# A change to a kernel

A Trainium2 kernel in raw Bass. Each change is traced through the code before it is run; then its result is given, and at the end why.

## The inputs

From the reference program:

~~~python
kernel_name = 'mk_adaln_ffn_d2_seqx_r8_b6c822'
~~~

The reference program's inputs, by name, type and shape:

~~~text
x: float32 [8, 256, 128]
cond_64: float32 [8, 64]
mask_BxS_bf1: bool [8, 256]
L0_cond_g_norm: float32 [128]
L0_cond_Wq: float32 [128, 1024]
L0_cond_Wkv: float32 [128, 128]
L0_cond_q_scale: float32 [64]
L0_cond_k_scale: float32 [64]
L0_cond_null_attn_bias: float32 [16]
L0_cond_w0: float32 [1, 128]
L0_cond_b0: float32 [128]
L0_cond_g0: float32 [128]
L0_cond_w1: float32 [128, 128]
L0_cond_b1: float32 [128]
L0_cond_g1: float32 [128]
L0_cond_w2: float32 [128, 16]
L0_cond_b2: float32 [16]
L0_cond_Wout: float32 [1024, 128]
L0_cond_g_out: float32 [128]
L0_ffn_Wr: float32 [128, 8]
L0_ffn_rb: float32 [8]
L0_ffn_W1: float32 [8, 128, 256]
L0_ffn_W2: float32 [8, 256, 128]
L0_ffn_W3: float32 [8, 128, 256]
L0_ffn_Ws1: float32 [128, 256]
L0_ffn_Ws2: float32 [256, 128]
L0_ffn_Ws3: float32 [128, 256]
L1_cond_wt: float32 [8, 128]
L1_cond_wg: float32 [8, 64]
L1_cond_w_gate: float32 [8, 128, 64]
L1_cond_w_up: float32 [8, 128, 64]
L1_cond_w_down: float32 [8, 64, 128]
L1_cond_sw_gate: float32 [128, 128]
L1_cond_sw_up: float32 [128, 128]
L1_cond_sw_down: float32 [128, 128]
L1_ffn_attn_mask: bool [512, 512]
L1_ffn_Wg: float32 [128, 16]
L1_ffn_Wq: float32 [16, 128, 64]
L1_ffn_bq: float32 [16, 64]
L1_ffn_Wkv: float32 [16, 128, 128]
L1_ffn_bkv: float32 [16, 128]
L1_ffn_Wo: float32 [16, 64, 128]
L1_ffn_bo: float32 [128]
L1_ffn_ln_g: float32 [128]
L1_ffn_ln_b: float32 [128]
~~~

## The kernel

This version passes the check below. Parts that the changes do not touch are left out, as marked.

~~~python
from contextlib import ExitStack
import concourse.bass as bass
from concourse import mybir
F32 = mybir.dt.float32
F32R = mybir.dt.float32r
I32 = mybir.dt.int32
BF16 = mybir.dt.bfloat16
U8 = mybir.dt.uint8
ALU = mybir.AluOpType
ACT = mybir.ActivationFunctionType
AX = mybir.AxisListType.X
P = 128
B, S, D = 8, 256, 128
T = S // P
HEADS, DH = 16, 64
PAIRS = HEADS // 2
GROUPS = HEADS // 4
HALF = HEADS // 2
E = 8
HID = 256
HC = HID // P
# ... lines 22 to 41 left out
NROWS = sum(n for _, n in ROWS)
# ... lines 43 to 47 left out
KT = S + 2
SB1, SB0 = 0, KT
SW = KT + P + 2
# ... lines 51 to 57 left out
LEAD = 3
# ... lines 59 to 62 left out
QROUNDS = 5
# ... lines 64 to 66 left out
def offsets(parts):
    at, out = 0, {}
# ... lines 69 to 72 left out
def parts(b):
    return {"att": 0 <= b < B, "pre": b < B - 1, "moe": 1 <= b <= B, "tail": b >= 2}
# ... lines 75 to 81 left out
        return sum(len(m_order(parts(i))) for i in range(-1, b))
    return b * len(M_ALL) + sum(len(m_order(parts(i))) for i in (-1, 0)) - len(M_ALL)
def m_use(name, b, has):
    return m_first(b) + m_order(has).index(name)
def d_use(name, m):
    return m * ND + D_ALL.index(name)
def each_reversed(ap):
    return bass.AP(ap.tensor, ap.offset + P - 1, [list(ap.ap[0]), [P, ap.free_size() // P], [-1, P]])
def wait(eng, sem, value):
    if isinstance(value, int) and value <= 0:
        return
    eng.wait_ge(sem, value)
class Steps:
    def __init__(self, eng, sem, per):
        self.eng, self.sem, self.per = eng, sem, per
    def start(self, b):
        self.b, self.k = b, 0
    def link(self, ins):
        self.k += 1
        ins.then_inc(self.sem, 1)
        self.eng.wait_ge(self.sem, self.b * self.per + self.k)
    def end(self):
        assert self.k == self.per, (self.k, self.per)
def build(nc, x_in, mask_in, split_in, down_in, rows_in, krows_in, cols_in, mats_in, sel_dram, rel_dram, out):
    with ExitStack() as ctx:
        def sb(name, shape, dt=F32):
            return ctx.enter_context(nc.sbuf_tensor(name, shape, dt))
        def sem(name):
            return ctx.enter_context(nc.semaphore(name))
        def bank(name):
            return ctx.enter_context(nc.psum_tensor(name, [P, 512], F32))
        bank_s = [bank("bank_s0"), bank("bank_s1")]
        bank_pt = bank("bank_pt")
        bank_pv = bank("bank_pv")
        bank_m = bank("bank_m")
# ... lines 117 to 122 left out
        bias_b = sb("bias_b", [P, HEADS, SW])
        mask_u8 = sb("mask_u8", [P, B, S], U8)
        mask_row, idle = sb("mask_row", [P, SW]), sb("idle", [P, HEADS + 2])
# ... lines 126 to 128 left out
        kscale = sb("kscale", [P, 1])
        cond_logit = sb("cond_logit", [P, B * E])
        null_out = sb("null_out", [P, D])
        xn = sb("xn", [P, T, D])
        xnT_hi, xnT_lo = sb("xnT_hi", [P, S], F32R), sb("xnT_lo", [P, S], F32R)
        q_raw = sb("q_raw", [P, T, HEADS * DH])
# ... lines 135 to 149 stand in the diff
        y_stat, y_mv = sb("y_stat", [P, T, 6]), sb("y_mv", [P, T, 2])
        y_var, y_rstd = sb("y_var", [P, T]), sb("y_rstd", [P, T])
        yT_hi, yT_lo = sb("yT_hi", [P, S], F32R), sb("yT_lo", [P, S], F32R)
        act_g = sb("act_g", [P, 512])
# ... lines 154 to 161 left out
        o_stat, o_mv = sb("o_stat", [P, T, 6]), sb("o_mv", [P, T, 2])
        o_var, o_rstd = sb("o_var", [P, T]), sb("o_rstd", [P, T])
        norm, resid = sb("norm", [P, T, D]), sb("resid", [P, T, D])
        rows = oT[:].rearrange("p a s -> p (a s)")[:, 0:NROWS]
# ... lines 166 to 172 stand in the diff
        hT = acc[:].rearrange("p t d -> p (t d)")
        rel = prob[0:HEADS, 3, 0:REL]
        nv_rep, nk_sq, nk_scale = yn[:, 0, :], acc[:, 0, :], acc[:, 1, 0:1]
        so, do, ro, ko, mo = offsets(SPLIT), offsets(DOWN), offsets(ROWS), offsets(KROWS), offsets(MATS)
        def piece(c):
            return HEAD + c * PIECE, min(HEAD + (c + 1) * PIECE, NSPLIT)
        def hi(name, a=0, n=None):
            at, size = so[name]
            return w_hi[:, at + a:at + a + (size if n is None else n)]
        def lo(name, a=0, n=None):
            at, size = so[name]
            return w_lo[:, at + a:at + a + (size if n is None else n)]
        def dn(name, i):
            return down[:, do[name][0] + i * D:do[name][0] + (i + 1) * D]
        def row(name):
            return rows[:, ro[name][0]:ro[name][0] + ro[name][1]]
# ... lines 189 to 194 left out
        ident = mat("ident")
        sel_in = probT[0:E].rearrange("p a s -> p (a s)")[:, 0:E // 2 * P]
        def mask_bias(engine, h):
            engine.tensor_tensor(bias_b[:, h, SB1:SB1 + S + 1], bias_all[:, h, :], mask_row[:, SB1:SB1 + S + 1], ALU.add)
            return engine.tensor_tensor(bias_b[:, h, SB0:SB0 + P + 1], bias_all[:, h, P:S + 1],
                                        mask_row[:, SB0:SB0 + P + 1], ALU.add)
        ld_small, ld_mats, ld_krows, ld_x0, ld_x = (sem(n) for n in ("ld_small", "ld_mats", "ld_krows", "ld_x0", "ld_x"))
        ld_mask, ld_down, ld_head = sem("ld_mask"), sem("ld_down"), sem("ld_head")
        ld_sel, ld_null = sem("ld_sel"), sem("ld_null")
        ld_piece = [sem(f"ld_piece{c}") for c in range(PIECES)]
        rel_stored, out_stored = sem("rel_stored"), sem("out_stored")
        bias_loaded = [sem(f"bias_loaded{g}") for g in range(GROUPS)]
        hi_split, lo_split = sem("hi_split"), sem("lo_split")
        head_hi, head_lo, sel_ready = sem("head_hi"), sem("head_lo"), sem("sel_ready")
        net_pe, net_act, net_dve, rel_ready = sem("net_pe"), sem("net_act"), sem("net_dve"), sem("rel_ready")
        set_pe, set_dve = sem("set_pe"), sem("set_dve")
        steps_norm, steps_route, steps_last = (sem(n) for n in ("steps_norm", "steps_route", "steps_last"))
        set_var, set_root = sem("set_var"), sem("set_root")
        steps_pre = sem("steps_pre")
        y_guarded, y_rooted, o_guarded, o_rooted = (sem(n) for n in ("y_guarded", "y_rooted", "o_guarded", "o_rooted"))
        sum_ready = sem("sum_ready")
# ... lines 216 to 223 stand in the diff
        r_stored, r_loaded, o_scaled = sem("r_stored"), sem("r_loaded"), sem("o_scaled")
        yn_ready = sem("yn_ready")
        g_full, act_ready, g_read = sem("g_full"), sem("act_ready"), sem("g_read")
        u_full, u_read = sem("u_full"), sem("u_read")
        w_hi_ready = sem("w_hi_ready")
        diff_ready, tanh_ready, w_ready = sem("diff_ready"), sem("tanh_ready"), sem("w_ready")
        resid_ready, norm_ready = sem("resid_ready"), sem("norm_ready")
        gain_ready, out_ready = sem("gain_ready"), sem("out_ready")
# ... lines 232 to 236 left out
        KT_ZEROED, NK_COLUMNS, NV_COPIED, COND_COPIED0, COND_COPIED1, LOGIT, SET = range(1, 8)
        @block.sync
        def _(sp):
            def spread_sums(i, b):
                n = 2 * b + i
                sp.wait_ge(m_free, m_use(f"RT{i}", b, parts(b)) + 1)
                wait(sp, r_loaded, 32 * n)
                if n == 0:
                    for g in range(GROUPS):
                        sp.wait_ge(bias_loaded[g], 16)
# ... lines 247 to 254 stand in the diff
                                 src).then_inc(r_loaded, 16)
            sp.dma_start(cols[:], cols_in).then_inc(ld_small, 16)
            net = ro["nk"][0]
            sp.dma_start(rows[:, 0:net], rows_in[0:net].partition_broadcast(P)).then_inc(ld_small, 16)
            x_v = x_in.rearrange("b (t p) d -> p (b t) d", p=P)
            sp.dma_start(x_sb[:, 0:T, :], x_v[:, 0:T, :]).then_inc(ld_x0, 16)
            sp.dma_start(mats[:], mats_in).then_inc(ld_mats, 16)
            sp.dma_start(stage_head, split_in[:, 0:HEAD]).then_inc(ld_head, 16)
            sp.dma_start(rows[:, net:NROWS], rows_in[net:NROWS].partition_broadcast(P)).then_inc(ld_null, 16)
            sp.dma_start(sel_in, sel_dram).then_inc(ld_sel, 16)
            sp.dma_start(mask_u8[:], mask_in.partition_broadcast(P)).then_inc(ld_mask, 16)
            sp.dma_start(krows[:], krows_in.partition_broadcast(P)).then_inc(ld_krows, 16)
            sp.dma_start(x_sb[:, T:B * T, :], x_v[:, T:B * T, :]).then_inc(ld_x, 16)
            sp.wait_ge(rel_ready, 1)
            sp.dma_start(rel_dram, rel).then_inc(rel_stored, 16)
            sp.wait_ge(rel_stored, 16)
            for g in range(GROUPS):
                band = bass.AP(rel_dram.tensor, 4 * g * REL, [[1, P], [REL, 4], [1, S]])
                sp.dma_start(bias_all[:, 4 * g:4 * g + 4, 0:S], band).then_inc(bias_loaded[g], 16)
            sp.dma_start(down[:], down_in).then_inc(ld_down, 16)
            for c in range(PIECES):
                if c >= 2:
                    sp.wait_ge(lo_split, c - 1)
                a, b = piece(c)
                sp.dma_start(stage[c % 2][:, 0:b - a], split_in[:, a:b]).then_inc(ld_piece[c], 16)
# ... lines 280 to 282 left out
            def store(m):
                sp.wait_ge(out_ready, m + 1)
                sp.dma_start(out_v[m], norm[:]).then_inc(out_stored, 16)
# ... lines 286 to 291 left out
            sp.wait_ge(out_stored, 16 * B)
        @block.tensor
        def _(pe):
            def split3(dst, a_hi, a_lo, b_hi, b_lo):
                nc.tensor.matmul(dst, a_hi, b_hi, start=True, stop=False)
                nc.tensor.matmul(dst, a_lo, b_hi, start=False, stop=False)
                return nc.tensor.matmul(dst, a_hi, b_lo, start=False, stop=True)
            def take_m(name, b, has):
                wait(pe, m_free, m_use(name, b, has))
# ... lines 301 to 321 stand in the diff
                wait(pe, pt_copied, n)
                p = prob[:, h % 4, :]
                nc.tensor.transpose(bank_pt[:, 0:P], p[:, SB0:SB0 + P], ident)
                nc.tensor.transpose(bank_pt[:, P:2 * P], p[:, SB1:SB1 + P], ident)
                nc.tensor.transpose(bank_pt[:, 2 * P:3 * P], p[:, SB1 + P:SB1 + 2 * P], ident).then_inc(pt_full, 1)
            def values(g, b):
                n = b * PAIRS + g
                pe.wait_ge(pt_copied, 2 * n + 2)
                if g == 0:
                    pe.wait_ge(val_ready, b + 1)
                wait(pe, o_copied, n)
                first, second = (probT[:, (2 * g + j) % 4, :] for j in range(2))
                low, high = bank_pv[0:DH, 0:S], bank_pv[DH:P, 0:S]
                nc.tensor.matmul(low, val[:, 0, :], first[:, 0:S], start=True, stop=False)
                nc.tensor.matmul(high, val[:, 0, :], second[:, 0:S], start=True, stop=False)
                nc.tensor.matmul(low[:, P:S], val[:, 1, :], first[:, S:S + P], start=False, stop=True)
                nc.tensor.matmul(high[:, P:S], val[:, 1, :], second[:, S:S + P], start=False,
                                 stop=True).then_inc(pv_done, 1)
            def sums_transpose(i, b, has):
                take_m(f"RT{i}", b, has)
                pe.wait_ge(sum_ready, 2 * b + i + 1)
                nc.tensor.transpose(bank_m[0:T * HALF, 0:P], r_sum[:, i],
                                    ident).then_inc(m_full, 1)
            def out_projection(b, has):
                take_m("WO", b, has)
                pe.wait_ge(o_scaled, 2 * b)
                for t in range(T):
                    for j in range(PAIRS):
                        mm = nc.tensor.matmul(bank_m[:, t * D:(t + 1) * D], oT[:, j, t * P:(t + 1) * P], dn("wout", j),
                                              start=(j == 0), stop=(j == PAIRS - 1))
                mm.then_inc(m_full, 1)
            def x_transposes(b, has):
                take_m("XT", b, has)
                pe.wait_ge(xn_ready, b + 2)
                for t in range(T):
                    mm = nc.tensor.transpose(bank_m[:, t * P:(t + 1) * P], xn[:, t, :], ident)
                mm.then_inc(m_full, 1)
            def q_round(r, b, has):
                take_m(f"Q{r}", b, has)
                t, c = r // 2, r % 2 * 512
                split3(bank_m[:], xnT_hi[:, t * P:(t + 1) * P], xnT_lo[:, t * P:(t + 1) * P],
                       hi("wq", c, 512), lo("wq", c, 512)).then_inc(m_full, 1)
            def kv_round(b, has):
                take_m("KV", b, has)
                for t in range(T):
                    mm = split3(bank_m[:, t * P:(t + 1) * P], xnT_hi[:, t * P:(t + 1) * P],
                                xnT_lo[:, t * P:(t + 1) * P], hi("wkv"), lo("wkv"))
                mm.then_inc(m_full, 1)
            def k_transposes(b, has):
                take_m("KT", b, has)
                pe.wait_ge(kn_ready, b + 2)
                for t in range(T):
                    mm = nc.tensor.transpose(bank_m[:, t * P:(t + 1) * P], kn[:, t, :], ident)
                mm.then_inc(m_full, 1)
            def take_d(name, m):
                wait(pe, d_free, d_use(name, m))
            def tok_transposes(name, src, ready, m):
# ... lines 379 to 381 left out
                for t in range(T):
                    mm = nc.tensor.transpose(bank_d[:, t * P:(t + 1) * P], src[:, t, :], ident)
                mm.then_inc(d_full, 1)
            def logits(name, weight, m):
                take_d(name, m)
                for t in range(T):
                    mm = split3(bank_d[:, t * E:(t + 1) * E], yT_hi[:, t * P:(t + 1) * P],
                                yT_lo[:, t * P:(t + 1) * P], hi(weight), lo(weight))
                mm.then_inc(d_full, 1)
            def gate_up(k, m):
                if k < X0:
                    parts = [(("w3", "w1"), (k * HC + c) * P) for c in range(HC)]
                else:
                    pairs = {X0: [X1 - 1], X0 + 1: [0, 1], X0 + 2: [2, 3]}[k]
                    parts = [(("mg", "mu"), j * P) for j in pairs]
                for side, (dst, read, full) in enumerate(((bank_g, g_read, g_full), (bank_u, u_read, u_full))):
                    wait(pe, read, m * NGU + k)
                    for c, (names, at) in enumerate(parts):
                        mm = split3(dst[:, c * S:(c + 1) * S], hi(names[side], at, P), lo(names[side], at, P),
                                    yT_hi[:], yT_lo[:])
                    mm.then_inc(full, 1)
            def expert_down(e, m):
                take_d(f"D{e}", m)
                pe.wait_ge(u_read, m * NGU + e + 1)
                for t in range(T):
                    for c in range(HC):
                        h0 = (e % 2) * 512 + c * S + t * P
                        mm = nc.tensor.matmul(bank_d[:, t * D:(t + 1) * D], hid[:, h0:h0 + P], dn("w2", e * HC + c),
                                              start=(c == 0), stop=(c == HC - 1))
                mm.then_inc(d_full, 1)
            def weight_transposes(m):
                take_d("WT", m)
                pe.wait_ge(w_ready, 2 * m + 2)
                for t in range(T):
                    mm = nc.tensor.transpose(bank_d[0:E, t * P:(t + 1) * P], w_tok[:, t, :], ident)
                mm.then_inc(d_full, 1)
            def weight_rows(r, m):
                take_d(f"WB{r}", m)
                for j in range(2):
                    dst, pair = bank_d[:, j * S:(j + 1) * S], sel[:, (2 * r + j) * P:(2 * r + j + 1) * P]
                    nc.tensor.matmul(dst, pair, wT_hi[:], start=True, stop=False)
                    mm = nc.tensor.matmul(dst, pair, wT_lo[:], start=False, stop=True)
                mm.then_inc(d_full, 1)
            def layer1_down(m):
                take_d("DOWN", m)
                for t in range(T):
                    for j in range(X1):
                        mm = nc.tensor.matmul(bank_d[:, t * D:(t + 1) * D], hid[:, j * S + t * P:j * S + (t + 1) * P],
                                              dn("wd", j), start=(j == 0), stop=(j == X1 - 1))
                mm.then_inc(d_full, 1)
            def turn(b, has):
                att, pre, moe, tail = (has[n] for n in ("att", "pre", "moe", "tail"))
                m, m1 = b - 1, b - 2
                for h in range(HEADS):
# ... lines 436 to 446 stand in the diff
                        k_transposes(b, has)
                    if isinstance(b, int) and b == 1 and h == 6:
                        pe.wait_ge(lo_split, PIECES)
# ... lines 450 to 456 left out
                    if pre and h == 1:
# ... lines 458 to 461 left out
                    if moe and h == 0:
                        values(PAIRS - 1, m)
# ... lines 464 to 493 left out
            def hidden_transposes(layer):
                pe.wait_ge(net_dve, (HS0, HS1)[layer])
                for t in range(2):
                    mm = nc.tensor.transpose(bank_pt[:, t * P:(t + 1) * P], hs[:, t, :], ident)
                mm.then_inc(net_pe, 1)
            first = parts(-1)
# ... lines 500 to 503 left out
            for t in range(2):
                mm = nc.tensor.matmul(bank_pv[:, t * D:(t + 1) * D], hT[:, t * P:(t + 1) * P], mat("w1m"),
                                      start=True, stop=True)
            mm.then_inc(net_pe, 1)
            pe.wait_ge(head_lo, 1)
            for r in range(4):
                q_round(r, -1, first)
            hidden_transposes(1)
            kv_round(-1, first)
# ... lines 513 to 515 left out
            nc.tensor.transpose(bank_s[1][:, 0:P], row("nk"), ident).then_inc(set_pe, 1)
            nc.tensor.transpose(bank_d[:, 0:P], row("nv"), ident).then_inc(set_pe, 1)
            for half, dst in enumerate((bank_u, bank_g)):
                for i in range(4):
                    b0 = (4 * half + i) * DH
                    mm = nc.tensor.transpose(dst[0:DH, i * P:(i + 1) * P], row("cond")[:, b0:b0 + DH], ident)
                mm.then_inc(set_pe, 1)
# ... lines 523 to 531 stand in the diff
                                      start=True, stop=True)
            mm.then_inc(set_pe, 1)
            pe.wait_ge(ld_down, 16)
            for j in range(PAIRS):
                mm = nc.tensor.matmul(bank_u[:, 0:D], nv_rep, dn("wout", j), start=(j == 0), stop=(j == PAIRS - 1))
            mm.then_inc(set_pe, 1)
            for b in range(B + 2):
                if b == 1:
                    pe.wait_ge(set_dve, SET)
                    pe.wait_ge(sel_ready, 1)
                turn(b, parts(b))
        @block.scalar
        def _(act):
            def split_hi(c):
                act.wait_ge(ld_piece[c], 16)
                a, b = piece(c)
                nc.scalar.activation(w_hi[:, a:b], stage[c % 2][:, 0:b - a], ACT.Copy).then_inc(hi_split, 1)
            def net_tanh(layer):
                act.wait_ge(net_dve, (TANH0_IN, TANH1_IN)[layer])
                nc.scalar.activation(hs, hb, ACT.Tanh, scale=0.5).then_inc(net_act, 1)
# ... lines 552 to 558 stand in the diff
                    i = nc.scalar.activation(dst, src, ACT.Copy, scale=scale)
# ... lines 560 to 571 stand in the diff
                    act.wait_ge(m_full, m_use("WO", b, has) + 1)
                nc.scalar.activation(oT[:, g, :].rearrange("p (t s) -> p t s", t=T), each_reversed(bank_pv[:, 0:S]),
                                     ACT.Copy).then_inc(o_copied, 1)
            def copy_sums(i, b, has):
                act.wait_ge(m_full, m_use(f"RT{i}", b, has) + 1)
                wait(act, r_stored, 16 * (2 * b + i - 1))
                nc.scalar.activation(rT[:, i, :], each_reversed(bank_m[0:T * HALF, 0:P]).rearrange("p a s -> p (a s)"),
                                     ACT.Copy).then_inc(m_free, 1)
            def copy_x(b, has):
                copy_m("XT", b, has, xnT_hi[:], col("g_norm")).then_inc(m_hi, 1)
            def copy_q_round(r, b, has):
                if r == 0:
                    wait(act, qn_ready, (b + 1) * GROUPS)
                copy_m(f"Q{r}", b, has, q_raw[:, r // 2, r % 2 * 512:(r % 2 + 1) * 512]).then_inc(m_free, 1)
            def copy_kv(b, has):
                wait(act, val_ready, b + 1)
# ... lines 588 to 596 stand in the diff
                p = prob[:, h % 4, :]
                for t, (at, w) in enumerate(((SB0, P + 1), (SB1, S + 1))):
                    i = nc.scalar.activation(p[:, at:at + w], p[:, at:at + w], ACT.Exp, scale=-1.0,
                                             bias=s_min[:, h % 4, t:t + 1], accum_out=s_sum[:, t, h:h + 1])
                i.then_inc(p_ready, 1)
            def copy_pt(h, b):
                n = b * HEADS + h
                act.wait_ge(pt_full, n + 1)
                wait(act, pv_done, n // 2 - 1)
                nc.scalar.activation(probT[:, h % 4, :], bank_pt[:, 0:3 * P], ACT.Copy).then_inc(pt_copied, 1)
            def gate_act(k, m):
                n = m * NGU + k
                act.wait_ge(g_full, n + 1)
                wait(act, g_read, n)
                w = S if k == X0 else 512
                if k < X0:
                    i = nc.scalar.activation(act_g[:, 0:w], bank_g[:, 0:w], ACT.Tanh, scale=0.5)
# ... lines 614 to 616 left out
            def copy_hi(name, scale, m):
                act.wait_ge(d_full, d_use(name, m) + 1)
                nc.scalar.activation(yT_hi[:], bank_d[:, 0:S], ACT.Copy, scale=scale).then_inc(d_hi, 1)
            def route_tanh(i, m):
                act.wait_ge(diff_ready, 2 * m + i + 1)
                nc.scalar.activation(ldiff[:], ldiff[:], ACT.Tanh, scale=1.0 if i == 0 else 0.5).then_inc(tanh_ready, 1)
            def turn(b, has):
                att, pre, moe, tail = (has[n] for n in ("att", "pre", "moe", "tail"))
                m, m1 = b - 1, b - 2
                for h in range(HEADS):
# ... lines 627 to 634 left out
                    if pre and h == 12:
# ... lines 636 to 640 left out
                    if tail:
# ... lines 642 to 645 left out
                        if h == 3:
                            act.wait_ge(d_full, d_use("WT", m1) + 1)
                            nc.scalar.activation(wT_hi[:], bank_d[0:E, 0:S], ACT.Copy).then_inc(w_hi_ready, 1)
                        if h in (1, 2, 3):
                            gate_act(X0 + h - 1, m1)
                    if moe and 6 < h < 6 + X0:
# ... lines 652 to 659 stand in the diff
                        copy_q(FIRST_PAIRS_AT[h], b + 1, b, has)
                    if tail and h == 5:
                        act.wait_ge(d_full, d_use("DOWN", m1) + 1)
                        wait(act, out_stored, 16 * m1)
                        nc.scalar.activation(norm[:].rearrange("p t d -> p (t d)"), bank_d[:, 0:T * D],
                                             ACT.Copy).then_inc(d_free, 1)
                    if pre and h in Q_AT:
                        copy_q_round(Q_AT[h], b, has)
                    if pre and h == 6:
# ... lines 669 to 671 left out
                    if att and h >= 5 and h % 2 == 1:
                        copy_o(h // 2 - 1, b, has)
                    if att and h in (6, 14):
                        copy_sums(h // 8, b, has)
                    ahead = h + LEAD
                    if att and ahead < HEADS:
                        exps(ahead, b)
                    if pre and ahead >= HEADS:
                        exps(ahead - HEADS, b + 1)
                    if piece_at(b, h) is not None:
                        split_hi(piece_at(b, h))
            first = parts(-1)
# ... lines 684 to 686 left out
            nc.scalar.activation(w_hi[:, 0:HEAD], stage_head, ACT.Copy).then_inc(head_hi, 1)
            nc.scalar.activation(sel[:], sel_in, ACT.Copy).then_inc(sel_ready, 1)
            copy_x(-1, first)
            copy_q_round(0, -1, first)
            net_tanh(1)
            for r in range(1, 4):
# ... lines 693 to 708 stand in the diff
        def _(pool):
            def inverse_root(y, x):
                return nc.gpsimd.tensor_tensor(y, x, minus_half[:, 0:x.shape[1]], ALU.pow)
            def split_lo(c):
                pool.wait_ge(hi_split, c + 1)
                a, b = piece(c)
                nc.gpsimd.tensor_tensor(w_lo[:, a:b], stage[c % 2][:, 0:b - a], w_hi[:, a:b].bitcast(F32),
                                        ALU.subtract).then_inc(lo_split, 1)
            def batch_mask(h, b, done=1):
                wait(pool, s_read, b * HEADS + h + 1)
                if h == 0:
                    pool.wait_ge(mask_ready, b + 2)
                mask_bias(nc.gpsimd, h).then_inc(batch_bias, done)
            def square(k, b, has):
# ... lines 723 to 730 stand in the diff
                else:
                    src = kv_raw[:, :, 0:DH]
                    dst = sq[:, k % 2, 0:T * DH].rearrange("p (t d) -> p t d", t=T)
                nc.gpsimd.tensor_tensor(dst, src, src, ALU.mult).then_inc(sq_ready, 1)
# ... lines 735 to 750 stand in the diff
                o = oT[:, i * PAIRS // 2:(i + 1) * PAIRS // 2, :]
                nc.gpsimd.tensor_tensor(o, o, r_rep[:], ALU.mult).then_inc(o_scaled, 1)
            def turn(b, has):
                for h in range(HEADS):
                    if has["moe"] and h == 0:
                        scale_o(1, b - 1)
                    if has["att"] and h == 11:
# ... lines 758 to 765 stand in the diff
                            square(Q_AT[h - 1], b, has)
                        if h == 7:
                            square(4, b, has)
# ... lines 769 to 774 left out
                    if has["tail"] and h == 1:
                        pool.wait_ge(d_free, d_use("X1T", b - 2))
                        wait(pool, out_ready, b - 2)
                        nc.gpsimd.tensor_tensor(resid[:], acc[:], krow("ln_b")[:, None, :].broadcast_to([P, T, D]),
                                                ALU.add).then_inc(resid_ready, 1)
                    if has["tail"] and h == 15:
                        pool.wait_ge(norm_ready, b - 1)
                        nc.gpsimd.tensor_tensor(norm[:], norm[:], krow("ln_g")[:, None, :].broadcast_to([P, T, D]),
# ... lines 783 to 786 left out
                    if piece_at(b, h) is not None:
                        split_lo(piece_at(b, h))
            first = parts(-1)
# ... lines 790 to 796 left out
            nc.gpsimd.tensor_tensor(w_lo[:, 0:HEAD], stage_head, w_hi[:, 0:HEAD].bitcast(F32),
                                    ALU.subtract).then_inc(head_lo, 1)
            for k in range(QROUNDS):
                square(k, -1, first)
                if k == 0:
# ... lines 802 to 808 stand in the diff
            for h in range(HEADS // 2):
                if h % 4 == 0:
                    pool.wait_ge(bias_loaded[h // 4], 16)
                if h == HEADS // 2 - 1:
                    pool.wait_ge(half_bias, 2)
# ... lines 814 to 821 stand in the diff
        def _(dve):
            V = nc.vector
            chain = Steps(dve, sem("steps_set"), 0)
            chain.start(0)
# ... lines 826 to 829 left out
            def rsqrt_begin(steps, y, x, tmp):
                steps.link(V.tensor_scalar(y.bitcast(I32), x.bitcast(I32), -0.5, RSQRT_MAGIC, ALU.mult, ALU.add))
                steps.link(V.tensor_tensor(tmp, y, y, ALU.mult))
                steps.link(V.scalar_tensor_tensor(out=tmp, in0=tmp, scalar=-0.5, in1=x, op0=ALU.mult, op1=ALU.mult))
                steps.link(V.scalar_tensor_tensor(out=y, in0=tmp, scalar=1.5, in1=y, op0=ALU.add, op1=ALU.mult))
            def rsqrt_end(steps, y, x, tmp):
                steps.link(V.tensor_tensor(tmp, y, y, ALU.mult))
                steps.link(V.scalar_tensor_tensor(out=tmp, in0=tmp, scalar=HALLEY_A, in1=x, op0=ALU.mult, op1=ALU.mult))
                steps.link(V.scalar_tensor_tensor(out=tmp, in0=tmp, scalar=HALLEY_B, in1=tmp, op0=ALU.add, op1=ALU.mult))
                steps.link(V.scalar_tensor_tensor(out=y, in0=tmp, scalar=1.875, in1=y, op0=ALU.add, op1=ALU.mult))
            def carry_wait(at):
                V.memset(idle[:, at:at + 1], 0.0)
            def score_min(h, b):
                n = b * HEADS + h
                dve.wait_ge(s_full, n + 1)
                dve.wait_ge(batch_bias, n + 1)
                wait(dve, pt_full, n - 3)
# ... lines 847 to 851 left out
                i.then_inc(s_read, 1)
# ... lines 853 to 857 left out
            def take_output(b, has):
                use = m_use("WO", b, has)
                dve.wait_ge(m_full, use + 1)
                V.tensor_tensor(yn[:], bank_m[:, 0:T * D].rearrange("p (t d) -> p t d", t=T),
                                null_out[:, None, :].broadcast_to([P, T, D]), ALU.add).then_inc(m_free, 1)
            def output_stats(b, has):
                norm_steps.start(b - 1)
                dve.wait_ge(m_free, m_use("WO", b, has) + 1)
# ... lines 866 to 880 left out
            def take_mask(b):
                wait(dve, batch_bias, (b + 1) * HEADS)
# ... lines 883 to 891 left out
            def x_low(b):
                dve.wait_ge(m_hi, b + 2)
                V.scalar_tensor_tensor(out=xnT_lo[:], in0=bank_m[:, 0:S], scalar=col("g_norm"),
                                       in1=xnT_hi[:].bitcast(F32), op0=ALU.mult, op1=ALU.subtract).then_inc(m_free, 1)
            def sum_squares(k, b):
                dve.wait_ge(sq_ready, (b + 1) * QROUNDS + k + 1)
                if k < 4:
                    dst, n = ss[:, k * E:(k + 1) * E], 512
                else:
                    dst, n = ss[:, T * HEADS:T * HEADS + T], T * DH
                V.tensor_reduce(dst, sq[:, k % 2, 0:n].rearrange("p (h d) -> p h d", d=DH), AX,
                                ALU.add).then_inc(ss_ready, 1)
            def inverse_norms(b):
                dve.wait_ge(ss_ready, (b + 2) * QROUNDS)
                pre_steps.start(b + 1)
                pre_steps.link(V.tensor_scalar(ss[:], ss[:], 1e-24, None, ALU.max))
                rsqrt_begin(pre_steps, rn[:], ss[:], rn_tmp[:])
            def normalise_k(b):
                rsqrt_end(pre_steps, rn[:], ss[:], rn_tmp[:])
                pre_steps.end()
                for t in range(T):
                    i = V.tensor_scalar(kn[:, t, :].rearrange("p (c d) -> p c d", c=2),
# ... lines 914 to 927 stand in the diff
                                ALU.subtract).then_inc(val_ready, 1)
            def token_low(name, i, scale, m):
                dve.wait_ge(d_hi, 2 * m + i + 1)
                V.scalar_tensor_tensor(out=yT_lo[:], in0=bank_d[:, 0:S], scalar=scale, in1=yT_hi[:].bitcast(F32),
                                       op0=ALU.mult, op1=ALU.subtract).then_inc(d_free, 1)
            def route_begin(i, m):
                route_steps.start(2 * m + i)
                each = [P, T, E]
                use = d_use(f"LOG{i}", m)
                dve.wait_ge(d_full, use + 1)
                src = bank_d[:, 0:T * E].rearrange("p (t e) -> p t e", t=T)
                if i == 0:
                    V.tensor_scalar(lg[:], src, SCALE_R0, None, ALU.mult).then_inc(d_free, 1)
                    dve.wait_ge(d_free, use + 1)
                    route_steps.link(V.tensor_tensor(cand[:, :, 0:E], lg[:], krow("rb")[:, None, :].broadcast_to(each),
                                                     ALU.add))
                else:
                    V.tensor_tensor(lg[:], src, cond_logit[:, bass.ds(m * E, E)][:, None, :].broadcast_to(each),
                                    ALU.add).then_inc(d_free, 1)
                    dve.wait_ge(d_free, use + 1)
                    route_steps.link(V.tensor_scalar(cand[:, :, 0:E], lg[:], 1.0, None, ALU.mult))
                carry_wait(HEADS)
                for t in range(T):
                    first = V.max(out=top8[:, t, :], in_=cand[:, t, 0:E])
# ... lines 952 to 972 left out
            def gate_up(k, m):
# ... lines 974 to 978 left out
                at = k % 2 * 512 if k < X0 else {X0: 4 * S, X0 + 1: 0, X0 + 2: 512}[k]
# ... lines 980 to 990 left out
            def add_expert(e, m):
                use = d_use(f"D{e}", m)
                dve.wait_ge(d_full, use + 1)
                wait(dve, d_free, use)
                if e == 0:
                    dve.wait_ge(w_ready, 2 * m + 1)
                    wait(dve, resid_ready, m)
                for t in range(T):
                    before = x_sb[:, m * T + t, :] if e == 0 else acc[:, t, :]
                    scale = w_tok[:, t, e:e + 1] if e < E else 0.5
# ... lines 1001 to 1003 left out
            def weights_low(m):
                dve.wait_ge(w_hi_ready, m + 1)
                V.tensor_tensor(wT_lo[:], bank_d[0:E, 0:S], wT_hi[:].bitcast(F32), ALU.subtract).then_inc(d_free, 1)
# ... lines 1007 to 1023 left out
            def last_scale(m):
                dve.wait_ge(o_rooted, m + 1)
                for t in range(T):
                    i = V.tensor_scalar(norm[:, t, :], norm[:, t, :], o_mv[:, t, 0:1], o_rstd[:, t:t + 1],
                                        ALU.subtract, ALU.mult)
                i.then_inc(norm_ready, 1)
            def turn(b, has):
                att, pre, moe, tail = (has[n] for n in ("att", "pre", "moe", "tail"))
                m, m1 = b - 1, b - 2
                for h in range(HEADS):
                    if pre and h == 0:
                        normalise_x(b)
                    if pre and h == 1:
                        x_low(b)
                    if att and h in (5, 13):
                        invert_sums(h // 8, b)
                    if moe and h == 3:
# ... lines 1041 to 1048 stand in the diff
                        if h == 3:
                            weights_low(m1)
                        if h in (1, 2, 3):
                            gate_up(X0 + h - 1, m1)
                    if moe and 6 < h < 6 + X0:
                        gate_up(h - 6, m)
                    ahead = h + LEAD
                    if att and ahead < HEADS:
                        score_min(ahead, b)
                    if pre and ahead >= HEADS:
                        score_min(ahead - HEADS, b + 1)
                    if att and h == 0:
# ... lines 1061 to 1097 left out
            def bias_layer(layer, early, *meanwhile):
# ... lines 1099 to 1121 left out
                V.tensor_tensor(hb, hb, row(f"g{layer}")[:, None, :].broadcast_to(both), ALU.mult).then_inc(net_dve, 1)
# ... lines 1123 to 1130 left out
            def x_stats(a, b, begin=True, end=True):
                if begin:
                    for i in range(a, b):
                        stat = V.bn_stats(x_stat[:, i, :], x_sb[:, i, :])
                    chain.link(stat)
                    for i in range(a, b):
                        stat = V.bn_aggr(x_mv[:, i, :], x_stat[:, i, :])
                    chain.link(stat)
# ... lines 1139 to 1146 left out
                normalise_x(-1)
            def null_key():
                V.tensor_tensor(kscale[:], col("q_scale"), col("k_scale"), ALU.mult)
                dve.wait_ge(ld_null, 16)
# ... lines 1151 to 1158 stand in the diff
                       lambda: sum_squares(2, -1))
            dve.wait_ge(net_pe, HW2)
            V.memset(rel[:, S:REL], BIG)
            V.tensor_scalar(rel[:, 0:S], bank_pv[0:HEADS, 0:S], col("b2", HEADS), -1.0, ALU.add,
                            ALU.mult).then_inc(rel_ready, 1)
            V.memset(mask_row[:, S:S + 2], 0.0)
            V.memset(mask_row[:, SB0 + P:SW], 0.0)
# ... lines 1166 to 1170 left out
            for k in range(3, QROUNDS):
                sum_squares(k, -1)
            inverse_norms(-1)
            normalise_k(-1)
# ... lines 1175 to 1186 stand in the diff
                dve.wait_ge(set_pe, COND_T0 + half)
                V.tensor_copy(cond_rep[:, 4 * half:4 * half + 4, :],
                              src[0:DH, :].rearrange("p (b n) -> p b n", b=4)).then_inc(set_dve, 1)
            dve.wait_ge(mask_ready, 1)
# ... lines 1191 to 1199 left out
            V.tensor_copy(cond_logit[:], bank_d[:, 0:B * E]).then_inc(set_dve, 1)
            x_stats(T, B * T, begin=False)
            dve.wait_ge(set_pe, NULL_OUT)
            V.tensor_copy(null_out[:], bank_u[:, 0:D]).then_inc(set_dve, 1)
            for b in range(B + 2):
                turn(b, parts(b))
def kernel(**inputs):
# ... lines 1207 to 1225 left out
    rows = c([i["L0_cond_w0"][0], i["L0_cond_b0"], i["L0_cond_g0"], i["L0_cond_b1"], i["L0_cond_g1"],
# ... lines 1227 to 1245 left out
~~~

## The check

Each version is built for the chip and then run in the instruction-level simulator with its race detector on. The run must end, and the outputs must be finite and agree with the reference within bounds. A version can fail by a data race, a semaphore race, a deadlock, NaN or inf, wrong values, a read of memory that it has not written, or a refusal by the build. The simulator fills memory that was never written with NaN and refuses most reads of bytes that still belong to an earlier tile. The race detector takes semaphore waits and drains, with what follows from them, as order. Queue order serves between TensorE's matmuls and transposes, except in the row-tile case below; on another engine it does not order a compute instruction's write after an earlier compute instruction's read, whatever the distance. It also counts as data races, when nothing orders them, two engines on one PSUM bank and 32-partition quadrant, reads included; two matmuls from different row tiles of one tiling mode into one bank and quadrant; and two Pool instructions in which different Q7 cores both read or both write the same 16 partitions, the cores being counted from each operand's start partition. A wait on an engine's compute instruction covers its earlier compute instructions. Most reads of SBUF or PSUM bytes last written under another tensor's name are refused, padding included.

## Change 1, to the kernel above

~~~diff
--- before.py
+++ after.py
@@ -135,15 +135,16 @@
         kv_raw = sb("kv_raw", [P, T, 2 * DH])
         sq = sb("sq", [P, 2, 512])
         ss, rn, rn_tmp = sb("ss", [P, NSUM]), sb("rn", [P, NSUM]), sb("rn_tmp", [P, NSUM])
-        qn = sb("qn", [P, T, HEADS, 2 * DH])
+        qn = sb("qn", [P, T, HEADS * DH])
         kn = sb("kn", [P, T, P])
         val = sb("val", [P, T, DH])
-        kT_hi, kT_lo = sb("kT_hi", [P, SW], F32R), sb("kT_lo", [P, SW], F32R)
-        qT = sb("qT", [P, 2, 2, S], F32R)
+        kT = sb("kT", [P, SW])
+        qT = sb("qT", [P, 2, S])
         prob = sb("prob", [P, 4, SW])
         s_min, s_sum = sb("s_min", [P, 4, T]), sb("s_sum", [P, T, HEADS])
         probT = sb("probT", [P, 4, 3 * P])
         r_sum = sb("r_sum", [P, 2, T * HALF])
+        r_rep = sb("r_rep", [P, PAIRS // 2, S])
         rT = sb("rT", [T * HALF, 2, P])
         oT = sb("oT", [P, PAIRS, S])
         yn = sb("yn", [P, T, D])
@@ -166,7 +167,6 @@
         later = bias_b[:].rearrange("p h w -> p (h w)")
         stage_head = later[:, 0:HEAD]
         cond_rep = probT[0:DH].rearrange("p a s -> p (a s)")[:, 4 * P:4 * P + B * P].rearrange("p (b n) -> p b n", b=B)
-        r_rep = sq[:].rearrange("p a s -> p (a s)").rearrange("p (g s) -> p g s", s=S)
         r_dram = bass.AP(rel_dram.tensor, 0, [[REL, T * HALF], [1, P]])
         stage = [hid[:, 0:PIECE], hid[:, PIECE:2 * PIECE]]
         hb, hs = (act_g[:, i * 2 * D:(i + 1) * 2 * D].rearrange("p (t d) -> p t d", t=2) for i in range(2))
@@ -216,8 +216,8 @@
         m_full, m_free, m_hi = sem("m_full"), sem("m_free"), sem("m_hi")
         d_full, d_free, d_hi = sem("d_full"), sem("d_free"), sem("d_hi")
         xn_ready, sq_ready, ss_ready = sem("xn_ready"), sem("sq_ready"), sem("ss_ready")
-        qm_ready, qh_ready, qn_ready = sem("qm_ready"), sem("qh_ready"), sem("qn_ready")
-        kn_ready, val_ready, k_hi = sem("kn_ready"), sem("val_ready"), sem("k_hi")
+        qn_ready = sem("qn_ready")
+        kn_ready, val_ready = sem("kn_ready"), sem("val_ready")
         batch_bias, mask_ready, half_bias = sem("batch_bias"), sem("mask_ready"), sem("half_bias")
         s_full, s_read, p_ready = sem("s_full"), sem("s_read"), sem("p_ready")
         pt_full, pt_copied, pv_done, o_copied = sem("pt_full"), sem("pt_copied"), sem("pv_done"), sem("o_copied")
@@ -247,8 +247,6 @@
                 sp.dma_start(r_dram, rT[:, i, :]).then_inc(r_stored, 16)
                 sp.wait_ge(r_stored, 16 * (n + 1))
                 wait(sp, o_scaled, n)
-                if i == 0 and parts(b)["pre"]:
-                    sp.wait_ge(ss_ready, (b + 2) * QROUNDS)
                 for j in range(2):
                     src = bass.AP(rel_dram.tensor, j * HALF * REL, [[0, DH], [REL, HALF], [1, P]])
                     sp.dma_start(r_rep[j * DH:(j + 1) * DH].rearrange("p g (t s) -> p (g t) s", t=T),
@@ -301,21 +299,20 @@
             def q_transposes(p, bq, b, has):
                 take_m(f"QP{p}", b, has)
                 pe.wait_ge(qn_ready, bq * GROUPS + p // 2 + 1)
-                for j in range(2):
-                    for t in range(T):
-                        mm = nc.tensor.transpose(bank_m[:, (j * T + t) * P:(j * T + t + 1) * P], qn[:, t, 2 * p + j, :],
-                                                 ident)
+                for t in range(T):
+                    mm = nc.tensor.transpose(bank_m[:, t * P:(t + 1) * P], qn[:, t, p * P:(p + 1) * P], ident)
                 mm.then_inc(m_full, 1)
-            def scores(h, bq, use=None):
-                if use is not None:
-                    pe.wait_ge(m_free, use + 1)
-                wait(pe, s_read, bq * HEADS + h - 1)
-                q = qT[:, h // 2 % 2, h % 2, :]
-                for t, (at, w) in enumerate(((SB0, P + 2), (SB1, S + 2))):
-                    dst = bank_s[h % 2][:, at:at + w]
-                    nc.tensor.matmul(dst, q[:, t * P:(t + 1) * P], kT_hi[:, at:at + w], start=True, stop=False)
-                    mm = nc.tensor.matmul(dst, q[:, t * P:(t + 1) * P], kT_lo[:, at:at + w], start=False, stop=True)
-                mm.then_inc(s_full, 1)
+            def scores(g, bq, use):
+                pe.wait_ge(m_free, use + 1)
+                wait(pe, s_read, bq * HEADS + 2 * g)
+                q = qT[:, g % 2, :]
+                for t, (at, w) in enumerate(((SB0, P + 1), (SB1, S + 1))):
+                    for j in range(2):
+                        rows = slice(j * DH, (j + 1) * DH)
+                        mm = nc.tensor.matmul(bank_s[j][:, at:at + w], q[rows, t * P:(t + 1) * P], kT[rows, at:at + w],
+                                              start=True, stop=True)
+                        if t == T - 1:
+                            mm.then_inc(s_full, 1)
             def p_transposes(h, b):
                 n = b * HEADS + h
                 pe.wait_ge(p_ready, n + 1)
@@ -436,11 +433,11 @@
                     if att and h == 0:
                         q_transposes(2, b, b, has)
                     ahead = h + LEAD
-                    if att and ahead < HEADS:
-                        scores(ahead, b, m_use(f"QP{ahead // 2}", b, has) if ahead % 2 == 0 else None)
-                    if pre and ahead >= HEADS:
-                        n = ahead - HEADS
-                        scores(n, b + 1, m_use(("KT", "QP1")[n // 2], b, has) if n % 2 == 0 else None)
+                    if att and ahead < HEADS and ahead % 2 == 0:
+                        scores(ahead // 2, b, m_use(f"QP{ahead // 2}", b, has))
+                    if pre and ahead >= HEADS and ahead % 2 == 0:
+                        n = (ahead - HEADS) // 2
+                        scores(n, b + 1, m_use(("KT", "QP1")[n], b, has))
                     if moe and h == 3:
                         out_projection(b, has)
                     if pre and h == 12:
@@ -523,9 +520,8 @@
             q_transposes(0, 0, -1, first)
             k_transposes(-1, first)
             scores(0, 0, m_use("KT", -1, first))
-            scores(1, 0)
             q_transposes(1, 0, -1, first)
-            scores(2, 0, m_use("QP1", -1, first))
+            scores(1, 0, m_use("QP1", -1, first))
             pe.wait_ge(set_dve, COND_COPIED1)
             for b in range(B):
                 mm = nc.tensor.matmul(bank_d[:, b * E:(b + 1) * E], cond_rep[:, b, :], mat("wg")[0:DH, :],
@@ -552,7 +548,9 @@
             def copy_m(name, b, has, dst, scale=None):
                 u = m_use(name, b, has)
                 wait(act, m_full, u + 1)
-                src = each_reversed(bank_m[:]) if name[0:2] == "QP" else bank_m[:, 0:dst.free_size()]
+                src = bank_m[:, 0:dst.free_size()]
+                if name[0:2] == "QP":
+                    src = each_reversed(src)
                 if scale is None:
                     i = nc.scalar.activation(dst, src, ACT.Copy)
                 else:
@@ -560,12 +558,7 @@
                 return i
             def copy_q(p, bq, b, has):
                 wait(act, s_full, bq * HEADS + 2 * p - 2)
-                copy_m(f"QP{p}", b, has, qT[:, p % 2, :, :].rearrange("p j (t s) -> p (j t) s", t=T)).then_inc(m_free, 1)
-            def q_high(g, b):
-                act.wait_ge(qm_ready, (b + 1) * GROUPS + g + 1)
-                nc.scalar.activation(qn[:, :, 4 * g:4 * g + 4, 0:DH].bitcast(F32R),
-                                     q_raw[:, :, 4 * g * DH:4 * (g + 1) * DH].rearrange("p t (h d) -> p t h d", d=DH),
-                                     ACT.Copy).then_inc(qh_ready, 1)
+                copy_m(f"QP{p}", b, has, qT[:, p % 2, :].rearrange("p (t s) -> p t s", t=T)).then_inc(m_free, 1)
             def copy_o(g, b, has):
                 act.wait_ge(pv_done, b * PAIRS + g + 1)
                 if g == 0 and has["moe"]:
@@ -588,9 +581,9 @@
                 copy_m("KV", b, has, kv_raw[:].rearrange("p t n -> p (t n)")).then_inc(m_free, 1)
             def copy_k(b, has):
                 wait(act, s_full, (b + 1) * HEADS)
-                copy_m("KT", b, has, kT_hi[:, SB1:SB1 + S], kscale[:, 0:1])
-                nc.scalar.activation(kT_hi[:, SB0:SB0 + P], bank_m[:, 0:P], ACT.Copy,
-                                     scale=kscale[:, 0:1]).then_inc(k_hi, 1)
+                copy_m("KT", b, has, kT[:, SB1:SB1 + S], kscale[:, 0:1])
+                nc.scalar.activation(kT[:, SB0:SB0 + P], bank_m[:, 0:P], ACT.Copy,
+                                     scale=kscale[:, 0:1]).then_inc(m_free, 1)
             def exps(h, b):
                 n = b * HEADS + h
                 act.wait_ge(s_read, n + 1)
@@ -652,8 +645,6 @@
                         gate_act(h - 6, m)
                     if att:
                         copy_pt(h, b)
-                    if pre and 10 <= h < 10 + GROUPS:
-                        q_high(h - 10, b)
                     if att and h in PAIRS_AT:
                         copy_q(PAIRS_AT[h], b, b, has)
                     if pre and h in FIRST_PAIRS_AT:
@@ -693,16 +684,12 @@
                 copy_q_round(r, -1, first)
             copy_kv(-1, first)
             act.wait_ge(set_dve, KT_ZEROED)
-            q_high(0, -1)
             copy_q(0, 0, -1, first)
             copy_k(-1, first)
             copy_q(1, 0, -1, first)
-            q_high(1, -1)
             exps(0, 0)
             exps(1, 0)
-            q_high(2, -1)
             exps(2, 0)
-            q_high(3, -1)
             for b in range(B + 2):
                 turn(b, parts(b))
         @block.gpsimd
@@ -723,8 +710,6 @@
                 name = f"Q{k}" if k < 4 else "KV"
                 pool.wait_ge(m_free, m_use(name, b, has) + 1)
                 wait(pool, ss_ready, (b + 1) * QROUNDS + k - 1)
-                if k == 0:
-                    wait(pool, o_scaled, 2 * b)
                 if k < 4:
                     src = q_raw[:, k // 2, k % 2 * 512:(k % 2 + 1) * 512]
                     dst = sq[:, k % 2, :]
@@ -735,16 +720,12 @@
             def normalise_q(g, b, has):
                 if g == 0:
                     pool.wait_ge(steps_pre, (b + 2) * PRE_STEPS)
-                q = q_raw[:, :, 4 * g * DH:4 * (g + 1) * DH].rearrange("p t (h d) -> p t h d", d=DH)
+                if g == GROUPS - 1 and b >= 0:
+                    pool.wait_ge(m_full, m_use("QP7", b, has) + 1)
+                q, normed = (x[:, :, 4 * g * DH:4 * (g + 1) * DH].rearrange("p t (h d) -> p t h d", d=DH) for x in (q_raw, qn))
                 inverse = rn[:, 0:T * HEADS].rearrange("p (t h) -> p t h", t=T)[:, :, 4 * g:4 * g + 4]
-                nc.gpsimd.tensor_tensor(q, q, inverse[:, :, :, None].broadcast_to([P, T, 4, DH]),
-                                        ALU.mult).then_inc(qm_ready, 1)
-            def q_low(g, b):
-                pool.wait_ge(qh_ready, (b + 1) * GROUPS + g + 1)
-                heads = qn[:, :, 4 * g:4 * g + 4, :]
-                nc.gpsimd.tensor_tensor(heads[:, :, :, DH:2 * DH],
-                                        q_raw[:, :, 4 * g * DH:4 * (g + 1) * DH].rearrange("p t (h d) -> p t h d", d=DH),
-                                        heads[:, :, :, 0:DH], ALU.subtract).then_inc(qn_ready, 1)
+                nc.gpsimd.tensor_tensor(normed, q, inverse[:, :, :, None].broadcast_to([P, T, 4, DH]),
+                                        ALU.mult).then_inc(qn_ready, 1)
             def scale_o(i, b):
                 pool.wait_ge(o_copied, b * PAIRS + (i + 1) * PAIRS // 2)
                 pool.wait_ge(r_loaded, 32 * (2 * b + i + 1))
@@ -758,8 +739,6 @@
                         scale_o(0, b)
                     if has["pre"]:
                         batch_mask(h, b)
-                        if 10 <= h < 10 + GROUPS:
-                            q_low(h - 10, b)
                         if 9 <= h < 9 + GROUPS:
                             normalise_q(h - 9, b, has)
                         if h - 1 in Q_AT:
@@ -802,7 +781,6 @@
                     pool.wait_ge(set_var, NET1_VAR)
                     inverse_root(y_rstd[:], y_var[:]).then_inc(set_root, 1)
             normalise_q(0, -1, first)
-            q_low(0, -1)
             pool.wait_ge(set_var, X_VAR)
             inverse_root(x_rstd[:, T:B * T], x_var[:, T:B * T]).then_inc(set_root, 1)
             pool.wait_ge(head_lo, 1)
@@ -814,8 +792,6 @@
                 batch_mask(h, -1, 1 if h < HEADS // 2 - 1 else 1 + HEADS // 2)
                 if h in (0, 2, 4):
                     normalise_q(h // 2 + 1, -1, first)
-                if h in (1, 3, 5):
-                    q_low(h // 2 + 1, -1)
             for b in range(B + 2):
                 turn(b, parts(b))
         @block.vector
@@ -914,14 +890,6 @@
                                         kv_raw[:, t, None, 0:DH].broadcast_to([P, 2, DH]),
                                         rn[:, T * HEADS + t:T * HEADS + t + 1], None, ALU.mult)
                 i.then_inc(kn_ready, 1)
-            def key_low(at, keys, scale=kscale):
-                cs = slice(at, at + keys.free_size())
-                return V.scalar_tensor_tensor(out=kT_lo[0:DH, cs], in0=keys, scalar=scale[0:DH, 0:1],
-                                              in1=kT_hi[0:DH, cs].bitcast(F32), op0=ALU.mult, op1=ALU.subtract)
-            def k_low(b):
-                dve.wait_ge(k_hi, b + 2)
-                key_low(SB1, bank_m[0:DH, 0:S])
-                key_low(SB0, bank_m[0:DH, 0:P]).then_inc(m_free, 1)
             def shift_values(b):
                 wait(dve, pv_done, b * PAIRS)
                 V.tensor_tensor(val[:], kv_raw[:, :, DH:2 * DH], krow("nv_row")[:, None, :].broadcast_to([P, T, DH]),
@@ -1041,8 +1009,6 @@
                         take_output(b, has)
                     if moe and h == 6:
                         token_low("YT", 0, col("g_out"), m)
-                    if pre and h == 12:
-                        k_low(b)
                     if tail:
                         if h == 0:
                             token_low("X1T", 1, 1.0, m1)
@@ -1151,8 +1117,7 @@
                 chain.link(V.tensor_tensor(nk_sq, row("nk"), row("nk"), ALU.mult))
                 V.tensor_scalar(kscale[:], kscale[:], -SCALE_QK, None, ALU.mult)
                 chain.link(V.tensor_reduce(ss[:, NSUM - 1:NSUM], nk_sq[:, 0:DH], AX, ALU.add))
-            V.memset(kT_hi[:].bitcast(F32), 0.0)
-            V.memset(kT_lo[:].bitcast(F32), 0.0).then_inc(set_dve, 1)
+            V.memset(kT[:], 0.0).then_inc(set_dve, 1)
             dve.wait_ge(ld_small, 32)
             bias_layer(0, lambda: None, first_stats, first_tokens, lambda: x_low(-1))
             bias_layer(1, null_key, lambda: sum_squares(0, -1), lambda: sum_squares(1, -1),
@@ -1175,12 +1140,10 @@
             chain.link(V.tensor_tensor(nk_scale, kscale[:], rn[:, NSUM - 1:NSUM], ALU.mult))
             dve.wait_ge(set_pe, NK_T)
             for at in (S, SB0 + P):
-                chain.link(V.tensor_scalar(kT_hi[:, at:at + 1], bank_s[1][:, 0:1], nk_scale, None, ALU.mult))
-                low = key_low(at, bank_s[1][0:DH, 0:1], nk_scale)
-            low.then_inc(set_dve, 1)
+                i = V.tensor_scalar(kT[:, at:at + 1], bank_s[1][:, 0:1], nk_scale, None, ALU.mult)
+            i.then_inc(set_dve, 1)
             dve.wait_ge(ld_x, 16)
             x_stats(T, B * T, end=False)
-            k_low(-1)
             dve.wait_ge(set_pe, NV_T)
             V.tensor_copy(nv_rep, bank_d[:, 0:P]).then_inc(set_dve, 1)
             for half, src in enumerate((bank_u, bank_g)):
~~~

### Trace

1. Hunks in order.
 - Buffers: `qn` halves; `kT_hi`/`kT_lo` become one F32 `kT [P, SW]`; `qT` becomes `[P, 2, S]` F32; `r_rep` gets its own tensor instead of a view of `sq`.
 - Semaphores `qm_ready`, `qh_ready`, `k_hi` are removed.
 - SP: `spread_sums` loses its `ss_ready` wait.
 - PE: `q_transposes` makes two transposes per pair. `scores` handles a pair at once, on partitions 0-63 into `bank_s[0]` and 64-127 into `bank_s[1]`. The turn and set-up calls follow.
 - ACT: `copy_m`/`copy_q` reshape, `q_high` goes, and `copy_k` writes `kT` and now increments `m_free`.
 - Pool: `square` loses its `o_scaled` wait; `normalise_q` writes `qn`, increments `qn_ready` and waits on `m_full` for QP7; `q_low` goes.
 - DVE: `key_low` and both `k_low` calls go; the memset and null-key columns go to `kT`.

2. Space. `qn` falls from 2·16·128·4 = 16384 to 8192 bytes per partition. `kT` saves 388·4 = 1552 and `qT` saves 2048; `r_rep` adds 4·256·4 = 4096. The total shrinks.

3. Does the private `r_rep` make the removed waits unnecessary? The `ss_ready` wait on SP and the `o_scaled` wait in `square` kept `sq` and `r_rep` apart. They no longer share bytes. Reuse of `r_rep` itself still goes through `wait(sp, o_scaled, n)`, and `scale_o` waits on `r_loaded`. This closes.

4. Do the row-tiled matmuls collide? In `scores`, j=0 uses operand partitions 0-63 and only `bank_s[0]`; j=1 uses 64-127 and only `bank_s[1]`. The Trainium skill's PSUM page forbids different row tiles in one bank and quadrant; here the banks differ. Columns 258..386 (SB0, 129 wide) and 0..256 fit in 512. Both operands start at the same partition, and all are F32. Each matmul is a start/stop group of its own, so a cleared bit in the bank loses no open sum.

5. Semaphore counts in `scores`. Each pair gives two `s_full` increments. Pair g waits for `s_read` ≥ 16·bq + 2g, so both earlier heads' bank reads are done: g=0 at bq=0 waits for nothing, g=1 for 2, g=7 for 14. `copy_q` waits for `s_full` ≥ 16·bq + 2p − 2, which covers pair p−2, the last user of slot p%2. The counts hold.

6. May `normalise_q` overwrite `qn` too early? At h=9, `batch_mask(9, b)` waits for `s_read` ≥ 16b+10, so pairs 0-4 are transposed and group 0 (pairs 0, 1) is free. At h=10 the wait is 16b+11, safe for pairs 2, 3; at h=11 it is 16b+12, safe for 4, 5. Group 3 waits for QP7's `m_full`. `q_raw` is rewritten only after `wait(act, qn_ready, (b + 1) * GROUPS)`. For b=-1 there is no earlier reader.

7. Removing `k_low`: what came with it? Formerly KT's `m_free` increment came from DVE, after `dve.wait_ge(k_hi, b + 2)`. Now ACT's second activation in `copy_k` gives the one increment, so the count is unchanged. In later turns the only other content of `kT` is the set-up columns, and `wait(act, s_full, (b + 1) * HEADS)` protects the keys from overwriting.

8. The set-up is different, because `k_low(-1)` stood after the null-key columns in the DVE stream. An `m_free` wait on it covered those columns as earlier DVE instructions. The new DVE order there is `normalise_k(-1)`, `chain.link(... nk_scale ...)`, `dve.wait_ge(set_pe, NK_T)`, then two
 `V.tensor_scalar(kT[:, at:at + 1], bank_s[1][:, 0:1], nk_scale, None, ALU.mult)` at columns 256 and 386, and then the `set_dve` increment that makes NK_COLUMNS = 2.

9. Does PE wait for value 2 before `scores(0, 0, m_use("KT", -1, first))`? Its set-up code from the `nk` transpose to that call is printed without a gap: nk, nv and cond transposes, `q_transposes(0, ...)`, `k_transposes(-1, first)`, `scores`. The waits there are `m_free`, `qn_ready` ≥ 1 and `kn_ready` ≥ 1. Lines 513-515 stand before the `nk` transpose; a wait for NK_COLUMNS there would be a cycle, because the columns need that transpose.

10. Could one of those waits bring the order indirectly?
 - `kn_ready` is raised in `normalise_k(-1)`, before the columns.
 - `qn_ready` ≥ 1 comes from `normalise_q(0, -1, first)`, which waits for `steps_pre`, completed inside `normalise_k(-1)`.
 - `m_free` for QP0 and KT comes from ACT, whose printed wait is `act.wait_ge(set_dve, KT_ZEROED)`, value 1, raised by the memset. `copy_q(0, 0, ...)` and `copy_k(-1, first)` add only `m_full` waits and `s_full` waits of zero or less.
 - `wait(pe, s_read, 0)` returns without waiting.
 None reaches the columns.

11. Collision of bytes. `scores(0, 0, ...)` reads `kT[rows, 258:387]` and `kT[rows, 0:257]`, so columns 386 and 256, which DVE may still be writing. It also writes `bank_s[1]` columns 258-386 and 0-256 for head 1, while DVE may still read `bank_s[1][:, 0:1]`, the null key. In the old code head 0 went to `bank_s[0]` first, and all of it followed `k_low(-1)`. Now two pairs of accesses are unordered: an SBUF write against a read, and a PSUM read against a write in one bank and quadrant.

12. Would values show it first? The columns hold zeros from `V.memset(kT[:], 0.0)`, so an early read is finite. In time DVE probably finishes the two short instructions while PE transposes and ACT copies, so values might even be right; a detector that takes only waits and drains, with what follows from them, as order still has no edge. Nothing here makes a cycle of waits, so no hang arises.

13. Remaining places. The `nk` transpose into `bank_s[1]` precedes the row-tile matmul with a different tiling mode, and its completion alone is not the DVE read's. `values` and `copy_o` are untouched.

14. Forecast: the missing edge from the null-key columns to the first pair of scores is met on every schedule, in set-up, before any output. A data race is expected on `kT` columns 256 and 386 or on `bank_s[1]`; wrong values are only a possible second effect.

Verdict before the run: it fails with a data race (chance of passing: 6 in 100).

### Result

The version failed with a data race.

~~~text
RaceCondition: Single-core race (core 0)
READ(kT) without proper synchronization with prior op WRITE(kT) which is DVE instruction #65, but this READ is only synchronized with DVE instructions through #62.
Prior Instruction I-6982 : DVE TensorScalarPtr out=[dt.float32@kT_set+386:[[388, 128], [1, 1]]] in=[dt.float32@bank_s1_set:[[512, 128], [1, 1]], dt.float32@acc_set+128:[[256, 128], [1, 1]]] op0=AluOpType.mult reverse0=False op1=AluOpType.bypass reverse1=False apply_transpose=False is_tensor_scalar_addr=False is_scalar_tensor_tensor=False is_tensor_tensor_scan=False negate_second_output=False  update:S[set_dve]++1
Current Instruction I-280 :  PE Matmult wait:S[m_free]>=8 out=[dt.float32@bank_s0_set+258:[[512, 128], [1, 129]]] in=[dt.float32@kT_set+258:[[388, 64], [1, 129]], dt.float32@qT_set:[[512, 64], [1, 128]]] start_tensor_calc=True stop_tensor_calc=True tile_size=(64, 128) tile_position=(0, 0) 
~~~

## Trying a fix

Steps 8 to 11 found this: DVE #65, I-6982, writes kT column 386 and raises set_dve, while PE I-280, the SB0 matmul of head 0, waits only for m_free>=8 and sees DVE through #62. PE needs the NK_COLUMNS edge after the nk transpose and before this scores call.

~~~diff
--- before.py
+++ after.py
@@ -520,4 +520,5 @@
             q_transposes(0, 0, -1, first)
             k_transposes(-1, first)
+            pe.wait_ge(set_dve, NK_COLUMNS)
             scores(0, 0, m_use("KT", -1, first))
             q_transposes(1, 0, -1, first)
~~~

The count of 2 covers both kT column writes and their bank_s[1] reads. DVE needs only normalise_k(-1), already implied by kn_ready, and the nk transpose issued earlier, so no cycle appears. Later set_dve increments follow the counted ones on DVE. The remaining risk is a hidden fault, chiefly scores(1, 0, ...) now waiting for s_read 2 while the set-up calls of score_min are likely in left-out lines. Chance of passing: 85 in 100.

The patched version passed the check.

The pass confirms, in the simulator, that the missing edge was the fault and that the added wait closes no cycle. It does not test the `bank_s[1]` pair alone, and the patched version was not run on a chip. This cures the fault and keeps the whole change. The placement of the set-up calls of `score_min`, named as a risk before the run, was a guess at left-out lines; the check shows no other place that needs mending.

## Why change 1 failed

The deciding rule is that a wait on an engine's compute instruction covers, besides that instruction, the same engine's earlier compute instructions and what that engine had waited for by then. Before the change the KT increment of `m_free` came from `k_low(-1)` on DVE, after the null-key columns, and so it covered them. The Trainium skill's overview says engines run in parallel and synchronize only through semaphores, so a chip is exposed too: a stale zero null key. How often timing loses there was not run.

The trace in hindsight. Steps 8 to 10 decided it, and they hold.

Step 11's second pair, DVE's read of `bank_s[1][:, 0:1]` against PE's write of that bank, is not named by the message. The patched version does not have it, since the same wait on `NK_COLUMNS` covers that read. Step 12's guess that values might come out right was not run. The patched version's pass supports, for the simulator, the closures of steps 3 to 7.

To carry over. When a semaphore increment moves from one engine to another, list every earlier instruction of the old engine that waiters on it relied on, set-up writes included, and find which remaining wait now covers each.
